# A change to a kernel

A Trainium2 kernel in raw Bass. Each change is traced through the code before it is run; then its result is given, and at the end why.

## The inputs

The reference program's inputs, by name, type and shape:

~~~text
x: float32 [4, 512, 512]
fside_BxS2xS2_0: float32 [4, 512, 512]
ctx_1024: float32 [4, 512, 256]
L0_attn_q_weight: float32 [512, 512]
L0_attn_k_weight: float32 [512, 512]
L0_attn_v_weight: float32 [512, 512]
L0_attn_o_weight: float32 [512, 512]
L0_attn_q_bias: float32 [512]
L0_attn_k_bias: float32 [512]
L0_attn_v_bias: float32 [512]
L0_attn_o_bias: float32 [512]
L0_ffn_router_w: float32 [8, 512]
L0_ffn_w1: float32 [2048, 512]
L0_ffn_b1: float32 [2048]
L0_ffn_w2: float32 [512, 2048]
L0_ffn_b2: float32 [512]
~~~

## The kernel

This version passes the check below. Parts that the changes do not touch are left out, as marked.

~~~python
from contextlib import ExitStack
import concourse.bass as bass
from concourse import mybir
F32, BF16, F16, U32 = mybir.dt.float32, mybir.dt.bfloat16, mybir.dt.float16, mybir.dt.uint32
ALU, ACT, AX = mybir.AluOpType, mybir.ActivationFunctionType, mybir.AxisListType
RMAX = bass.bass_isa.ReduceOp.max
P = 128
B, S, D = 4, 512, 512
T = B * S
NT = T // P
CT = D // P
HEADS, DH = 32, 16
CHUNK = 64
NC = T // CHUNK
GH = 4
NG = HEADS // GH
NI = B * NG
# ... lines 18 to 23 stand in the diff
HALVES = ((0, 0), (0, 1), (1, 0))
E, CAP, FF = 8, 128, 2048
SLOTS = E * CAP
ST = SLOTS // P
FT = FF // P
FFH = D // 2
EPS = 1e-6
Q8 = 127.0
RING = 4
MROW = 48
# ... lines 34 to 36 left out
ROW_UNIT = 2.0 ** 12
QK_TOP = 2.0 ** 12
QK_BOUND = 1400.0 * QMAX
class Own:
    def __init__(self, eng, sem):
        self.eng, self.sem, self.n = eng, sem, 0
    def __call__(self, ins):
        self.n += 1
        ins.then_inc(self.sem, 1)
        self.eng.wait_ge(self.sem, self.n)
def decoder_kernel(nc, x, fside, ctxw, wq, wk, wv, wo, wt, brows, router, w1, b1, w2, b2, out):
    ctx = ExitStack()
    with ctx:
        def sb(name, shape, dt=F32):
            return ctx.enter_context(nc.sbuf_tensor(name, shape, dt))
        def sem(name):
            return ctx.enter_context(nc.semaphore(name))
        def dram(name, shape, dt=F32):
            return nc.dram_tensor(name, shape, dt, kind="Internal").ap()
        slab = [sb(f"slab{i}", [P, 8192]) for i in range(5)]
        WB = sb("WB", [P, 4, CT, D], BF16)
        X = slab[0][:, :].rearrange("p (t d) -> p t d", d=D)
        HT = slab[1][:, :].rearrange("p (b c t) -> p b c t", b=B, c=CT)
        QT = slab[2][:, 0:4096].bitcast(BF16).rearrange("p (b c t) -> p b c t", b=B, c=CT)
        QTF = slab[2][:, 0:4096].bitcast(BF16)
# ... lines 62 to 67 left out
        V = slab[4][:, :].rearrange("p (b g k c) -> p b g k c", b=B, g=NG, k=KB)
# ... lines 69 to 74 left out
        QP = slab[2][:, 4096:6144].bitcast(F16).rearrange("p (r h q) -> p r h q", r=RING, h=2)
        KP = slab[2][:, 6144:8192].bitcast(F16).rearrange("p (r h q) -> p r h q", r=RING, h=2)
        identh = slab[2][:, 0:64].bitcast(F16)
        PROB = slab[3][:, :].rearrange("p (k h q) -> p k h q", k=KB, h=GH)
        CTX = slab[1][:, :].rearrange("p (g q) -> p g q", q=S)
        H2 = slab[1][:, :].rearrange("p (t d) -> p t d", d=D)
        DIN = (D, FFH)
        def tiles(n, lo, width, dt=F32):
            a = slab[n][:, lo:lo + (width * 4 if dt == F32 else width * 2)]
            a = a if dt == F32 else a.bitcast(dt)
            return a.rearrange("p (t d) -> p t d", t=4)
        def turned(n, lo, w):
            return slab[n][:, lo:lo + w * 2].bitcast(BF16).rearrange("p (i t) -> p i t", i=w // P)
        LSTEPS = 2 * B
# ... lines 89 to 126 left out
        EARLY = NI - RING
        ROWS_A = (B - 1) * NG * GH
        WOT = sb("WOT", [P, CT, D])
        HB = sb("HB", [P, 4, D])
        SWV, SWO = sb("SWV", [P, D]), sb("SWO", [P, D])
        identf, ones = sb("identf", [P, P]), sb("ones", [P, P])
        identb = sb("identb", [P, P], BF16)
        LWM = [HB[:, 0], HB[:, 1]]
        CXS = HB[:, 0:2]
        VST = HB[:, 2:4].rearrange("p r (k h c) -> p r k h c", k=KB, h=GH)
        stats = sb("stats", [P, NT, 6])
        mv = sb("mv", [P, NT, 2])
        ve, rstd, half = sb("ve", [P, NT]), sb("rstd", [P, NT]), sb("half", [P, NT])
        sw, swi, wamax = sb("sw", [P, 4, CT]), sb("swi", [P, 4, CT]), sb("wamax", [P, CT])
        brow = sb("brow", [4, D])
        hot = sb("hot", [P, S], BF16)
        PARTS = 3 * NC // B
        COMB, GROUP = HB[0:8, 0, 0:64].bitcast(BF16), HB[0:4, 0, 128:256]
# ... lines 145 to 150 stand in the diff
        MS = SWV[:, 128:144].bitcast(F16)
        MS_PARTS = MS.rearrange("p (a c n) -> p c a n", a=2, c=2)
        MT = SWV[0:32, 0:128].bitcast(F16).rearrange("p (a q) -> p a q", a=2)
        rnd = sb("rnd", [P, 4])
        below = rnd[:, 2:4]
        bound, bounds, qk_scale = sb("bound", [P, 4]), sb("bounds", [P, 4]), sb("qk_scale", [P, 4])
        lr, ls, lsi = sb("lr", [P, CT]), sb("ls", [P, CT]), sb("lsi", [P, CT])
        roots = small["mx"][:, 2 * CT:4 * CT].rearrange("p (a i) -> p a i", a=2)
        lmax = small["mx"][:, 0:2 * CT].rearrange("p (a i) -> p a i", a=2)
        lsc = [small["sc"][:, 2 * CT * c:2 * CT * (c + 1)].rearrange("p (a i) -> p a i", a=2) for c in range(2)]
        lin = [small["inv"][:, 2 * CT * c:2 * CT * (c + 1)].rearrange("p (a i) -> p a i", a=2) for c in range(2)]
# ... lines 162 to 178 left out
        TOP, IDX = route(NT, E), route(NT, E, dt=U32)
# ... lines 180 to 191 left out
        dest, row, tile = (route(NT, dt=U32) for _ in range(3))
# ... lines 193 to 196 left out
        sid, src = route(ST, dt=U32), route(ST, dt=U32)
        RWRAW = route(D)
        LGT = route(S)
        assert at[0] <= 4096
        b1col = sb("b1col", [P, FT])
        fsum = small["cmax"][:, 0:3]
        fsumb = small["cmax"][:, 15:16]
        spare = small["cmax"][:, 16:17]
        ftop = small["cmax"][:, 3:6]
        froot = small["cmax"][:, 6:8]
        fbound = small["cmax"][:, 8:10]
        fw = small["cmax"][:, 10:12]
        fback1, fhid, fback2 = (small["cmax"][:, n:n + 1] for n in (12, 13, 14))
        b2row = WOT[:, 0]
        YR = WOT[:, 1:3]
        PS = ctx.enter_context(nc.psum_tensor("PS", [P, 8, 512], F32))
        WTRB = PS[:, 4:6, :].rearrange("p a b -> p (a b)").bitcast(BF16).rearrange("p (i o) -> p i o", i=CT)
        QKS = [dram(f"{n}_split", [3, NI, 2 * DH, 2, S], F16) for n in "qk"]
        pick = [small[n][0:4, :] for n in ("mx", "cmax", "pw")]
        CBX = [t.rearrange("p (c r) -> p c r", c=CT) for t in (slab[3][:, 7680:8192], slab[4][:, 5376:5888])]
        CBT = small["mn"][:, :].rearrange("p (c n) -> p c n", c=CT)
        DEN = dram("denominators", [NI * GH, S])
        BCN = B * CT * (S // CHUNK)
        def bc(ap):
            return ap.unsqueeze(2).broadcast_to([P, ap.shape[1], CHUNK])
        def by_chain(ap):
            return ap.rearrange("p (a b t) -> p a b t", a=2, b=2)
        def by_chunk(ap):
# ... lines 225 to 231 stand in the diff
        x_in = [sem(f"x_in{b}") for b in range(B)]
        w_in = [sem(f"w_in{m}") for m in range(4)]
        b_in, wt_in, dgi_ready, hot_ready, swi_ready, swi_out = (
            sem(n) for n in ("b_in", "wt_in", "dgi_ready", "hot_ready", "swi_ready", "swi_out"))
        hot_mm, dgo_ready = sem("hot_mm"), sem("dgo_ready")
        dve_own, pool_own = sem("dve_own"), sem("pool_own")
        consts = sem("consts")
        sw_ready, w_scaled, wi_ready, wb_tr, wb_out = (
            sem(n) for n in ("sw_ready", "w_scaled", "wi_ready", "wb_tr", "wb_out"))
        ve_ready, rstd_ready, rows_ready, rows_tr, rows_out = (
# ... lines 242 to 247 stand in the diff
        bound_ready, bounds_ready, scale_ready, kp_ready, identh_ready = (
            sem(n) for n in ("bound_ready", "bounds_ready", "scale_ready", "kp_ready", "identh_ready"))
        split_out = [sem(f"split_out{r}") for r in range(3)]
        v_mm, v_scaled = sem("v_mm"), sem("v_scaled")
        qk_in = [sem(f"qk_in{r}") for r in range(RING)]
        s_ready, s_free, ms_ready, mt_ready, mt_copied = (
            sem(n) for n in ("s_ready", "s_free", "ms_ready", "mt_ready", "mt_copied"))
        mrow_in = [sem("mrow_in0"), sem("mrow_in1")]
        st_ready, probs, vst_ready, pv_done, cx_copied = (
            sem(n) for n in ("st_ready", "probs", "vst_ready", "pv_done", "cx_copied"))
        cx_out = [sem("cx_out0"), sem("cx_out1")]
        den_in = [sem("den_in0"), sem("den_in1")]
        rd_ready, rb_mm = sem("rd_ready"), sem("rb_mm")
        norm_done = sem("norm_done")
        o_mm, o_scaled, x1_done = (sem(n) for n in ("o_mm", "o_scaled", "x1_done"))
        lw_in = [sem(f"lw_in{n}") for n in range(4)]
        l_xabs, l_wabs, l_h2, l_max, l_maxt, l_ratio, l_root, l_roots, l_row, l_xs, l_scale, l_xscaled, l_scaled, l_xq, l_wq, l_qt, l_rowt, l_out = (
            sem("l_" + n) for n in ("xabs", "wabs", "h2", "max", "maxt", "ratio", "root", "roots", "row", "xs", "scale", "xscaled", "scaled", "xq", "wq", "qt",
                                    "rowt", "out"))
        l_wmax, l_mm, l_h, l_silu = sem("l_wmax"), sem("l_mm"), sem("l_h"), sem("l_silu")
        x2_done, x2_out, w1_in, w2_in, b12_in, rw_in = (
            sem(n) for n in ("x2_done", "x2_out", "w1_in", "w2_in", "b12_in", "rw_in"))
        lgt_ready, logit_tr, wt_out, rwt_ready, logit_mm, lg_ready, lg_exp = (
            sem(n) for n in ("lgt_ready", "logit_tr", "wt_out", "rwt_ready", "logit_mm", "lg_ready", "lg_exp"))
        oh_ready, cum_ready, any_ready, rank_ready, place_ready, slot_mm, same_ready, tot_mm, tot_ready = (
            sem(n) for n in ("oh_ready", "cum_ready", "any_ready", "rank_ready", "place_ready", "slot_mm", "same_ready",
                             "tot_mm", "tot_ready"))
        sid_ready = sem("sid_ready")
        xg_in = [sem(f"xg_in{t}") for t in range(ST)]
        sq_ready, b1_ready, f_mm, f_sum, f_top, f_scales, wt_lo, x_lo, gelu_done, hid_lo = (
            sem(n) for n in ("sq_ready", "b1_ready", "f_mm", "f_sum", "f_top", "f_scales", "wt_lo", "x_lo", "gelu_done", "hid_lo"))
        f1_mm, gelu_out, f2_mm, y_ready, y_out = (sem(n) for n in ("f1_mm", "gelu_out", "f2_mm", "y_ready", "y_out"))
        def steps(eng, body):
            for i in range(RING):
                body(i, i)
            with eng.Fori(1, NI // RING - 1) as n:
                for r in range(RING):
                    body(n * RING + r, r)
            for i in range(NI - RING, NI):
                body(i, i % RING)
# ... lines 288 to 291 left out
        SBANKS = (0, 2)
# ... lines 293 to 307 left out
        def pairs(i, lo=0, hi=8):
            for n in range(lo, hi):
# ... lines 310 to 317 left out
        def _(sp):
# ... lines 319 to 329 left out
            sp.dma_start(brow[:, :], brows).then_inc(b_in, 16)
            for m in (2, 3):
                sp.wait_ge(wi_ready, m - 1)
# ... lines 333 to 341 left out
            def store_split(u):
                sp.wait_ge(qk_l, u + 1)
                half, m, o = u // 8, u % 2, u % 8 // 2
                for slot, part in enumerate((Q_PARTS, K_PARTS)[m]):
                    sp.dma_start(QKS[m][slot].rearrange("(b g) x h q -> (g x h) b q", b=B)[P * o:P * o + P, 2 * half:2 * half + 2],
                                 SPLIT[:, u % 3, part].rearrange("p (b q) -> p b q", b=2)).then_inc(split_out[u % 3], 16)
            for u in range(NT):
                store_split(u)
                if u == 4:
                    sp.wait_ge(kp_ready, 1)
# ... lines 352 to 366 left out
            def send_context(i, r):
                sp.wait_ge(cx_copied, i + 1)
                g = (i - r % 2) // 2 if isinstance(i, int) else (i - r % 2) * S
                for h in range(GH):
                    p0 = 64 * (r % 2) + DH * h
                    dst = CTX[p0:p0 + DH, g] if isinstance(i, int) else slab[1][p0:p0 + DH, bass.ds((i - r % 2) * (S // 2), S)]
                    sp.dma_start(dst, CXS[32 * h:32 * h + DH, r % 2]).then_inc(cx_out[r % 2], 16)
                sp.dma_start(DEN[bass.ds(i * GH, GH)], CXS[DH:P:32, r % 2]).then_inc(cx_out[r % 2], 16)
            def body(i, r):
                if exists(i + 3):
                    wait(sp, st_ready, 16 * i)
                    load_qk(i + 3, (r + 3) % RING)
                if exists(i + 1):
                    send_maxima(i + 1, r + 1)
                if not (isinstance(i, int) and i == 0):
                    send_context(i - 1, (r - 1) % RING)
# ... lines 383 to 386 left out
            send_context(NI - 1, RING - 1)
# ... lines 388 to 399 left out
            sp.dma_start(b2row, b2.unsqueeze(0).broadcast_to([P, D])).then_inc(b12_in, 16)
# ... lines 401 to 405 left out
            sp.wait_ge(logit_mm, B)
# ... lines 407 to 409 left out
        def _(pool):
# ... lines 411 to 415 left out
            nc.gpsimd.memset(ones[:, :], 1.0).then_inc(consts, 1)
            own(nc.gpsimd.memset(rnd[:, 0:1], ROUND))
            nc.gpsimd.memset(rnd[:, 1:2], -ROUND).then_inc(consts, 1)
            def diagonal(dst, scale, signal):
                nc.gpsimd.tensor_tensor(dst.rearrange("p (o q) -> p o q", q=P),
                                        identf[:, :].unsqueeze(1).broadcast_to([P, CT, P]),
                                        scale.unsqueeze(2).broadcast_to([P, CT, P]), ALU.mult).then_inc(signal, 1)
# ... lines 423 to 430 left out
            def inv_std(lo, hi, k):
                pool.wait_ge(ve_ready, k)
                r, v, h = (by_chain(a[:, :])[:, :, lo:hi] for a in (rstd, ve, half))
                nc.gpsimd.tensor_tensor(r, v, h, ALU.pow).then_inc(rstd_ready, 1)
            def quantise(k):
                pool.wait_ge(tm_ready, k)
                nc.gpsimd.partition_all_reduce(tmaxb[:, :], tm[:, :], P, RMAX).then_inc(tmax_ready, 1)
            pool.wait_ge(consts, 3)
            weight_diagonals(0)
            weight_diagonals(1)
            inv_std(0, 2, 1)
            pool.wait_ge(bound_ready, 1)
            nc.gpsimd.partition_all_reduce(bounds[:, :], bound[:, :], P, RMAX).then_inc(bounds_ready, 1)
# ... lines 444 to 452 stand in the diff
                wait(pool, pv_done, KB * (i - 1))
                src = slab[4][:, bass.ds(i * (KB * 64), KB * 64)].rearrange("p (k h j) -> p k h j", k=KB, h=GH)
                for k in range(KB):
                    ins = nc.gpsimd.tensor_copy(VST[:, r % 2, k, :, 0:DH], src[:, k])
                ins.then_inc(vst_ready, 1)
                if isinstance(i, int) and i in (EARLY, EARLY + 1):
                    n = 64 * (i - EARLY)
                    nc.gpsimd.tensor_copy(SPREAD.rearrange("p (r j) -> p r j", j=DH)[:, n:n + 64],
                                          identf[:, n:n + 64].unsqueeze(2).broadcast_to([P, 64, DH])).then_inc(consts, 1)
            steps(pool, body)
            pool.wait_ge(rb_mm, B * CT)
# ... lines 464 to 494 left out
            own(nc.gpsimd.iota(LGT[:, 0:P].bitcast(U32), pattern=[[1, P]], base=0, channel_multiplier=0))
            own(nc.gpsimd.tensor_copy(iotap, LGT[:, 0:P].bitcast(U32)))
# ... lines 497 to 500 left out
            for h in range(2):
                own(nc.gpsimd.tensor_copy(later[:, h].rearrange("p (t e) -> p t e", e=E),
                                          same.unsqueeze(1).broadcast_to([P, 2 * NT, E])))
# ... lines 504 to 514 left out
            pool.wait_ge(x2_out, 16 * B)
# ... lines 516 to 526 left out
        def _(dve):
# ... lines 528 to 530 left out
            def weight(m):
                dve.wait_ge(w_in[m], 16)
                own(nc.vector.tensor_reduce(wamax[:, :], WR[:, m % 2], AX.X, ALU.max, apply_absolute_value=True))
                own(nc.vector.tensor_scalar(sw[:, m], wamax[:, :], 1.0 / QMAX, 1e-9, ALU.mult, ALU.max))
                nc.vector.reciprocal(swi[:, m], sw[:, m]).then_inc(sw_ready, 1)
            def statistics(lo, hi):
                for t in range(lo, hi):
                    ins = nc.vector.bn_stats(stats[:, t], X[:, t])
                own(ins)
            def moments(lo, hi):
                for t in range(NT):
                    if lo <= t // KB % 2 < hi:
                        ins = nc.vector.bn_aggr(mv[:, t], stats[:, t])
                own(ins)
                nc.vector.tensor_scalar(by_chain(ve[:, :])[:, :, lo:hi], by_chain(mv[:, :, 1])[:, :, lo:hi], LN_EPS, None,
                                        ALU.add).then_inc(ve_ready, 1)
            def moments_of(b):
# ... lines 548 to 550 left out
                nc.vector.tensor_scalar(ve[:, KB * b:KB * b + KB], mv[:, KB * b:KB * b + KB, 1], LN_EPS, None,
                                        ALU.add).then_inc(ve_ready, 1)
            def normal_rows(k, tiles, first=0):
                for n, t in enumerate(tiles, first):
                    if n >= 4:
                        dve.wait_ge(rows_tr, NT * (k - 1) + n - 3)
                    nc.vector.tensor_scalar(HB[:, n % 4], X[:, t], mv[:, t, 0:1], rstd[:, t:t + 1],
                                            ALU.subtract, ALU.mult).then_inc(rows_ready, 1)
            def extremes(b):
                lo, hi = b * BCN // B, (b + 1) * BCN // B
                _, v = quantised(lo, hi)
                nc.vector.tensor_reduce(small["mx"][:, lo:hi], v, AX.X, ALU.max)
                own(nc.vector.tensor_reduce(small["mn"][:, lo:hi], v, AX.X, ALU.min))
            def bound_of_scores():
# ... lines 565 to 567 left out
                own(nc.vector.tensor_reduce(qk_scale[0:4, 0:1], brow[:, :], AX.X, ALU.max, apply_absolute_value=True))
                nc.vector.tensor_scalar(bound[0:4, 2:4], identf[0:4, 0:2], qk_scale[0:4, 0:1], None,
                                        ALU.mult).then_inc(bound_ready, 1)
            def scales_of_scores():
                dve.wait_ge(bounds_ready, 1)
                own(nc.vector.scalar_tensor_tensor(bounds[:, 0:2], bounds[:, 0:2], QK_BOUND, bounds[:, 2:4], ALU.mult, ALU.add))
                nc.vector.scalar_tensor_tensor(qk_scale[:, 2:3], bounds[:, 0:1], QK_TOP ** -2.0, bounds[:, 1:2], ALU.mult,
                                               ALU.mult).then_inc(scale_ready, 1)
                own(nc.vector.reciprocal(bounds[:, 2:4], bounds[:, 0:2]))
                own(nc.vector.tensor_scalar(qk_scale[:, 0:2], bounds[:, 2:4], QK_TOP, None, ALU.mult))
            def chunk_bias_parts(k, ps, scale, part, first=0):
                y = CBY[:, first:first + part.shape[1]]
                dve.wait_ge(cb_ready, k)
                own(nc.vector.tensor_tensor(y, ps, scale, ALU.mult))
                for g in range(2):
                    own(nc.vector.tensor_copy(part, y))
                    ins = nc.vector.scalar_tensor_tensor(part if g else y, part, below[:, g:g + 1], y, ALU.mult, ALU.add)
                    if g == 0:
                        own(ins)
                ins.then_inc(cbp_ready, 1)
# ... lines 588 to 593 stand in the diff
                own(nc.vector.tensor_tensor(flat["mn"], flat["cbias"], flat["mn"], ALU.subtract))
                own(nc.vector.tensor_tensor(flat["cmax"], flat["mx"], flat["mn"], ALU.max))
# ... lines 596 to 623 stand in the diff
                                            s0i[:, :].rearrange("p (b n) -> p b n", b=B).unsqueeze(1).broadcast_to(
                                                [P, CT, B, NC // B]), ALU.mult))
                nc.vector.tensor_copy(CBX[k - 1].rearrange("p c (b g n) -> p (c b) g n", b=B, g=4),
                                      flat["mn"].rearrange("p (c n) -> p c n", n=NC // B).unsqueeze(2).broadcast_to(
                                          [P, CT * B, 4, NC // B]))
                for n, m in enumerate(((0, 1, 2), (3,))[k - 1]):
                    ins = nc.vector.tensor_scalar(pick[n].rearrange("p (b g n) -> p b g n", b=B, g=4),
# ... lines 631 to 652 stand in the diff
            dve.wait_ge(hot_mm, 2)
            nc.vector.tensor_copy(hot[:, :], PS[:, 7, :]).then_inc(hot_ready, 1)
            nc.vector.tensor_copy(below[:, :], PS[:, 6, 0:2]).then_inc(hot_ready, 1)
            for b in range(B):
                dve.wait_ge(x_in[b], 16)
                statistics(KB * b, KB * b + KB)
                if b < 2:
# ... lines 660 to 668 stand in the diff
                extremes(b)
            def bias_parts():
                dve.wait_ge(swi_out, 3)
                chunk_bias_parts(1, PS[:, 5:7], SWI[:, 0:2], CBP[:, 0:2])
                chunk_bias_parts(1, PS[:, 7:8], SWI[:, 2:3], CBP[:, 2:3], 2)
            quantise(1, bias_parts)
            for m in range(2):
                ins = nc.vector.tensor_tensor(AQ[:, m], s0[:, :].unsqueeze(1).broadcast_to([P, CT, NC]),
                                              sw[:, m].unsqueeze(2).broadcast_to([P, CT, NC]), ALU.mult)
# ... lines 678 to 681 left out
            def rest(u):
                dve.wait_ge(qk_h, u + 1)
                nc.vector.tensor_tensor(SPLIT[:, u % 3, 1], XF[u % 3], SPLIT[:, u % 3, 0], ALU.subtract).then_inc(qk_l, 1)
            for u in range(NT):
# ... lines 686 to 689 left out
                ps = PS[:, qk_banks(u):qk_banks(u) + 2].rearrange("p a (n k) -> p (a n) k", k=CHUNK)
                nc.vector.tensor_tensor(by_chunk(XF[u % 3]), ps, bc(AQ[:, m, o, 16 * half:16 * half + 16]),
# ... lines 692 to 701 left out
            def maxima(i, r):
                for j, ahead, x, n in pairs(i):
                    ring, bank = (r + ahead) % RING, SBANKS[x % 2]
                    dve.wait_ge(s_ready, 8 * j + x + 1)
                    nc.vector.tensor_reduce(NM[:, ring].rearrange("p (a x) -> p a x", a=2)[:, :, x], PS[:, bank:bank + 2, :], AX.X,
                                            ALU.max, negate=True).then_inc(s_free, 1)
                    if x == 7:
# ... lines 709 to 711 left out
                        nc.vector.tensor_scalar(MS_PARTS[:, 0], nm, 1.0 / ROW_UNIT, None, ALU.mult).then_inc(ms_ready, 1)
                        dve.wait_ge(ms_ready, 2 * j + 1)
                        nc.vector.scalar_tensor_tensor(MS_PARTS[:, 1], nm, 1.0 / ROW_UNIT, MS_PARTS[:, 0], ALU.mult,
                                                       ALU.subtract).then_inc(ms_ready, 1)
                    if n == TURN_STEP and exists(i + 1):
                        turned_maxima(i + 1, (r + 1) % RING)
                if isinstance(i, int) and i == NI - 2:
                    turned_maxima(i + 1, (r + 1) % RING)
# ... lines 720 to 726 left out
            for n in range(B * CT):
                if n == 0:
                    dve.wait_ge(den_in[0], 16)
                    nc.vector.reciprocal(RECIP[0:ROWS_A], DENS[0:ROWS_A]).then_inc(rd_ready, 1)
                if n == 2 * CT:
                    dve.wait_ge(den_in[1], 16)
                    nc.vector.reciprocal(RECIP[ROWS_A:P], DENS[ROWS_A:P]).then_inc(rd_ready, 1)
# ... lines 734 to 738 left out
            def bias_parts():
                dve.wait_ge(swi_out, 4)
                chunk_bias_parts(2, PS[:, 7:8], SWIO.unsqueeze(1), CBPO.unsqueeze(1))
            quantise(2, bias_parts)
            def residual(t):
                dve.wait_ge(o_scaled, t + 1)
                nc.vector.tensor_tensor(X[:, t], X[:, t], HB[:, t % 4], ALU.add).then_inc(x1_done, 1)
# ... lines 746 to 764 left out
            def largest_of_tiles(dst, a, signal):
                own(nc.vector.tensor_tensor(a[:, 0:2], a[:, 0:2], a[:, 2:4], ALU.max))
                nc.vector.tensor_tensor(dst, a[:, 0], a[:, 1], ALU.max).then_inc(signal, 1)
# ... lines 768 to 787 left out
            def both_roots(n):
# ... lines 789 to 791 left out
                nc.vector.reciprocal(roots[:, 0, 0:ic], roots[:, 1, 0:ic]).then_inc(l_roots, 1)
# ... lines 793 to 798 left out
            def steps_of_rounding(n):
# ... lines 800 to 804 left out
                nc.vector.reciprocal(lin[c], lsc[c]).then_inc(l_scale, 1)
# ... lines 806 to 859 left out
            nc.vector.tensor_reduce(same, identf[:, :].rearrange("p (k e) -> p e k", e=E), AX.X, ALU.add).then_inc(same_ready, 1)
# ... lines 861 to 892 left out
            nc.vector.tensor_tensor(LG, LG, mxl.unsqueeze(2).broadcast_to([P, NT, E]), ALU.subtract).then_inc(lg_ready, 1)
# ... lines 894 to 942 left out
            nc.vector.tensor_scalar(src, SMETA[:, :, 0], -1.0, 0.0, ALU.add, ALU.max).then_inc(sid_ready, 1)
            own(nc.vector.tensor_reduce(SMETA[:, :, 1:4], slot[:, :, 2:RECORD].rearrange("p t (g k) -> p t g k", k=3), AX.X, ALU.add))
            own(nc.vector.tensor_scalar(cnt[:, 0:ST], SMETA[:, :, 0], 0.0, float(T + 1), ALU.is_equal, ALU.mult))
            nc.vector.scalar_tensor_tensor(sid, SMETA[:, :, 0], -1.0, cnt[:, 0:ST], ALU.add, ALU.add).then_inc(sid_ready, 1)
# ... lines 947 to 957 left out
            def low(k):
                raw, hi, lo = piece(k)
                dve.wait_ge(wt_out, k + 1)
                nc.vector.scalar_tensor_tensor(lo, raw, fw[:, k // 4:k // 4 + 1], hi, ALU.mult, ALU.subtract).then_inc(wt_lo, 1)
            low(0)
            low(1)
            def low_rows(t):
                dve.wait_ge(rows_out, 2 * NT + t + 1)
                nc.vector.tensor_tensor(XGT[:, 1, :, P * t:P * t + P], PS[:, 6 + t % 2].rearrange("p (c q) -> p c q", c=CT),
                                        XGT[:, 0, :, P * t:P * t + P], ALU.subtract).then_inc(x_lo, 1)
            for t in range(ST):
                dve.wait_ge(xg_in[t], 16)
                dve.wait_ge(rows_tr, 2 * NT + t - 3)
                nc.vector.tensor_scalar(HB[:, t % 4], XG[:, t], SMETA[:, t, 2:3], SMETA[:, t, 3:4],
                                        ALU.subtract, ALU.mult).then_inc(rows_ready, 1)
# ... lines 973 to 982 left out
            own(nc.vector.reciprocal(fback2, froot[:, 1:2]))
# ... lines 984 to 986 left out
            for n in range(2 * FT):
                h, j = n // FT, n % FT
                dve.wait_ge(gelu_out, n + 1)
                nc.vector.scalar_tensor_tensor(HID[h][:, 1, j], HB[:, n % 4], fhid, HID[h][:, 0, j], ALU.mult,
                                               ALU.subtract).then_inc(hid_lo, 1)
                if n in (6, 8, 10, 12):
                    low(n // 2 + 1)
            for t in range(ST):
                dve.wait_ge(f2_mm, t + 1)
                own(nc.vector.scalar_tensor_tensor(YR[:, t % 2], PS[:, 4 + t % 2], fback2, b2row, ALU.mult, ALU.add))
                nc.vector.scalar_tensor_tensor(XG[:, t], YR[:, t % 2], SMETA[:, t, 1:2], XG[:, t], ALU.mult,
                                               ALU.add).then_inc(y_ready, 1)
        @block.tensor
        def _(pe):
            pe.wait_ge(consts, 2)
            pe.wait_ge(dve_own, 1)
            def weight(m):
                pe.wait_ge(wi_ready, m + 1)
                pe.wait_ge(wb_out, m)
                for o in range(CT):
                    for i in range(CT):
                        ins = nc.tensor.transpose(WTRB[:, i, P * o:P * o + P], WI[:, m % 2, o, P * i:P * i + P], identb[:, :])
                ins.then_inc(wb_tr, 1)
            pe.wait_ge(consts, 4)
            pe.wait_ge(dve_own, 3)
            nc.tensor.matmul(PS[:, 7, :].rearrange("p (j c) -> p j c", c=CHUNK),
                             COMB,
                             identb[0:8, 0:8].unsqueeze(2).broadcast_to([8, 8, CHUNK]), start=True,
# ... lines 1015 to 1029 left out
            weight(0)
            weight(1)
# ... lines 1032 to 1034 left out
            weight(2)
            weight(3)
            pe.wait_ge(wb_out, 4)
            for m in range(3):
                pe.wait_ge(dgi_ready, m + 1)
                nc.tensor.matmul(PS[:, m, :], ones[:, :], DGI[:, m], start=True, stop=True).then_inc(swi_ready, 1)
            pe.wait_ge(dg_ready, 2)
            for n in range(2):
                nc.tensor.matmul(PS[:, 4 + n, :], ones[:, :], DGS[:, n], start=True, stop=True).then_inc(swrow_ready, 1)
            def chunk_bias(k, first, banks):
                pe.wait_ge(cbt_ready, k)
                for n, bank in enumerate(banks):
                    m = first + n
                    for i in range(CT):
                        nc.tensor.matmul(PS[:, bank, :], CBX[k - 1][:, i], WT3[:, m, i] if m < 3 else WOT[:, i],
                                         start=i == 0, stop=False)
                    ins = nc.tensor.matmul(PS[:, bank, :], pick[n], brow[:, :], start=False, stop=True)
                ins.then_inc(cb_ready, 1)
            pe.wait_ge(swi_out, 1)
            pe.wait_ge(wt_in, 64)
            pe.wait_ge(b_in, 16)
            pe.wait_ge(swi_out, 3)
            chunk_bias(1, 0, (5, 6, 7))
            pe.wait_ge(hot_ready, 2)
            pe.wait_ge(q_dve, 1)
            for u in range(NT):
                half, m, o = u // 8, u % 2, u % 8 // 2
                if u == 8:
                    pe.wait_ge(q_dve, 2)
                    pe.wait_ge(q_act, 1)
# ... lines 1065 to 1089 left out
            def scores(i, r, lo, hi):
                for j, ahead, x, n in pairs(i, lo, hi):
                    ring, bank = (r + ahead) % RING, SBANKS[x % 2]
                    if x == 0:
                        pe.wait_ge(qk_in[ring], j * (64 // RING) + (64 - 64 // RING * ring))
                    wait(pe, s_free, 8 * j + x - 1)
                    p, t = x // 4, x % 4
                    for a in range(2):
                        rows = slice(LOW * a, LOW * a + MROW)
                        ins = nc.tensor.matmul(PS[:, bank + a, :], QP[rows, ring, p, P * t:P * t + P], KP[rows, ring, p, :],
# ... lines 1100 to 1115 left out
            def context(i, r, k, half):
# ... lines 1117 to 1121 left out
                cols = slice(S // 2 * half, S // 2 * half + S // 2)
# ... lines 1123 to 1171 left out
            pe.wait_ge(norm_done, B * CT)
            pe.wait_ge(dgo_ready, 1)
            pe.wait_ge(cx_copied, NI)
            nc.tensor.matmul(PS[:, 6, :], ones[:, :], DGO, start=True, stop=True).then_inc(swi_ready, 1)
            chunk_bias(2, 3, (7,))
            pe.wait_ge(q_dve, 3)
            for t in range(NT):
                if t == 8:
                    pe.wait_ge(q_dve, 4)
# ... lines 1181 to 1250 left out
            pe.wait_ge(l_h, 8 * B)
# ... lines 1252 to 1265 left out
            pe.wait_ge(lgt_ready, B)
# ... lines 1267 to 1271 left out
            nc.tensor.matmul(PS[:, 1, 1:2], ones[:, :], fsum[:, 1:2], start=True, stop=True)
            nc.tensor.matmul(PS[:, 1, 0:1], ones[:, :], fsum[:, 0:1], start=True, stop=False)
            nc.tensor.matmul(PS[:, 1, 0:1], ones[:, :], fsumb, start=False, stop=True).then_inc(f_mm, 1)
# ... lines 1275 to 1281 left out
            for h in range(2):
                ins = nc.tensor.matmul(PS[:, 5, 0:2 * NT * E], totals[:, h:h + 1].broadcast_to([P, P]), later[:, h], start=False,
# ... lines 1284 to 1289 left out
            nc.tensor.matmul(PS[:, 7, 0:NT], rank_totals[0:NT, 0:1].broadcast_to([NT, P]), strict[0:NT], start=False,
# ... lines 1291 to 1298 left out
            nc.tensor.matmul(PS[:, 4, 0:1], ones[:, :], fsum[:, 2:3], start=True, stop=True).then_inc(f_mm, 1)
            norm(3, ST // 2)
            pe.wait_ge(x_lo, ST // 2)
            for n in range(2 * FT):
# ... lines 1303 to 1311 left out
                for i in range(CT):
                    for a, b in HALVES:
                        ins = nc.tensor.matmul(PS[:, n % 4], W1T[:, a, i, P * j:P * j + P], XGT[:, b, i, S * h:S * h + S],
# ... lines 1315 to 1328 left out
        def _(act):
            def weight(m):
                act.wait_ge(wb_tr, m + 1)
                nc.scalar.activation(WB[:, m], WTRB, ACT.Copy).then_inc(wb_out, 1)
            def turned_rows(n, dst, bank):
                act.wait_ge(rows_tr, n + 1)
                nc.scalar.activation(dst, PS[:, bank].rearrange("p (c q) -> p c q", c=CT), ACT.Copy).then_inc(rows_out, 1)
# ... lines 1336 to 1338 left out
            def round_weight(m):
                act.wait_ge(sw_ready, m + 1)
                if m:
                    act.wait_ge(wi_ready, m)
                for o in range(CT):
                    nc.scalar.activation(WTMP[:, o], WR[:, m % 2, o], ACT.Identity, bias=rnd[:, 0:1],
                                         scale=swi[:, m, o:o + 1]).then_inc(w_scaled, 1)
                act.wait_ge(w_scaled, CT * (m + 1))
                if m >= 2:
                    act.wait_ge(wb_tr, m - 1)
                nc.scalar.activation(WI[:, m % 2], WTMP[:, :, :], ACT.Identity, bias=rnd[:, 1:2]).then_inc(wi_ready, 1)
# ... lines 1350 to 1357 stand in the diff
                                             scale=scale[:, q:q + 1] if scale else 1.0).then_inc(q_step, 1)
                    count_q[0] += hi - lo
                    act.wait_ge(q_step, count_q[0])
                nc.scalar.activation(a, a, ACT.Identity, bias=rnd[:, 1:2]).then_inc(q_step, 1)
                count_q[0] += 1
                act.wait_ge(q_step, count_q[0])
                for q in range(lo, hi):
                    part, _ = quantised(q, q + 1)
                    ins = nc.scalar.activation(QTF[:, CHUNK * q:CHUNK * q + CHUNK], part, ACT.Copy,
                                               scale=small["pws"][:, q:q + 1])
# ... lines 1368 to 1372 left out
            weight(0)
            weight(1)
            norm(1, range(NT))
            round_weight(2)
            round_weight(3)
            weight(2)
            weight(3)
            act.wait_ge(swi_ready, 3)
            nc.scalar.activation(SWI, PS[:, 0:3], ACT.Copy).then_inc(swi_out, 1)
            for n, row in enumerate((SWV, SWO)):
# ... lines 1383 to 1388 stand in the diff
                    act.wait_ge(split_out[u % 3], 48 * (u // 3))
                nc.scalar.activation(SPLIT[:, u % 3, 0], XF[u % 3], ACT.Copy).then_inc(qk_h, 1)
            act.wait_ge(scale_ready, 1)
            score_scale = act.alloc_register("score_scale")
            act.load(score_scale, qk_scale[0:1, 2:3].bitcast(mybir.dt.int32))
            act.wait_ge(qk_l, NT)
            for r in range(3):
                act.wait_ge(split_out[r], 48 * len(range(r, NT, 3)))
            def copy_context(i, r):
                act.wait_ge(pv_done, KB * i + KB)
                wait(act, cx_out[r % 2], 40 * (i - r % 2))
                nc.scalar.activation(CXS[:, r % 2], PS[:, 6, :], ACT.Copy).then_inc(cx_copied, 1)
            def body(i, r):
                for t in range(16):
# ... lines 1403 to 1406 left out
                    nc.scalar.activation(PROB[:, k, 2 * a + p], PS[:, st_bank(t), :], ACT.Exp,
                                         scale=score_scale).then_inc(probs, 1)
                    if t == 7 and not (isinstance(i, int) and i == 0):
                        copy_context(i - 1, (r - 1) % RING)
            steps(act, body)
            copy_context(NI - 1, RING - 1)
            act.wait_ge(swi_ready, 4)
            nc.scalar.activation(SWIO, PS[:, 6, :], ACT.Copy).then_inc(swi_out, 1)
# ... lines 1415 to 1433 left out
            for n in range(LSTEPS):
# ... lines 1435 to 1442 left out
                for t in range(4):
                    nc.scalar.activation(LW[c][a][:, t], LW[c][a][:, t], ACT.Identity, bias=rnd[:, 0:1],
                                         scale=lin[c][:, 1, t:t + 1]).then_inc(l_scaled, 1)
                act.wait_ge(l_scaled, 4 * n + 4)
                nc.scalar.activation(LWQ[c][a], LW[c][a], ACT.Identity, bias=rnd[:, 1:2]).then_inc(l_wq, 1)
                act.wait_ge(l_rowt, n + 1)
                nc.scalar.activation(ROWW[c], PS[:, 4 * c], ACT.Copy).then_inc(l_out, 1)
                xi = xin(n)
                for t in range(4):
                    nc.scalar.activation(xi[:, t], xi[:, t], ACT.Identity, bias=rnd[:, 0:1],
                                         scale=lin[c][:, 0, t:t + 1]).then_inc(l_xscaled, 1)
                act.wait_ge(l_xscaled, 4 * n + 4)
                nc.scalar.activation(LXQ[c][a], xi, ACT.Identity, bias=rnd[:, 1:2]).then_inc(l_xq, 1)
                for k, dst in ((1, LWT), (0, LXT)):
                    ps = PS[:, 4 * c + 2 * (1 - k):4 * c + 2 * (1 - k) + 2].rearrange("p a b -> p (a b)").bitcast(BF16)
                    act.wait_ge(l_qt, 2 * n + 2 - k)
                    nc.scalar.activation(dst[c][a], ps[:, 0:4 * width(n)].rearrange("p (i t) -> p i t", t=S),
                                         ACT.Copy).then_inc(l_out, 1)
            nc.scalar.activation(spare, rnd[:, 0:1], ACT.Exp, scale=0.0).then_inc(lg_exp, 1)
# ... lines 1462 to 1470 left out
            for k in range(4):
                nc.scalar.activation(W1T[:, 0, :, D * k:D * k + D], WRAW1[:, :, D * k:D * k + D], ACT.Copy,
                                     scale=fw[:, 0:1]).then_inc(wt_out, 1)
            act.wait_ge(x2_done, B)
# ... lines 1475 to 1478 left out
            act.wait_ge(x2_out, 16 * B)
# ... lines 1480 to 1482 left out
            for n in range(2 * FT):
# ... lines 1484 to 1490 left out
                nc.scalar.activation(HB[:, n % 4], PS[:, n % 4], ACT.Gelu, bias=b1col[:, j:j + 1],
                                     scale=fback1).then_inc(gelu_done, 1)
                act.wait_ge(gelu_done, n + 1)
                nc.scalar.activation(HID[h][:, 0, j], HB[:, n % 4], ACT.Copy, scale=fhid).then_inc(gelu_out, 1)
                if n in (1, 3, 5, 7):
                    k = n // 2
                    act.wait_ge(f_scales, 3)
                    nc.scalar.activation(W2T[:, 0, 4 * k:4 * k + 4], WRAW2[:, 4 * k:4 * k + 4], ACT.Copy,
                                         scale=fw[:, 1:2]).then_inc(wt_out, 1)
# ... lines 1500 to 1527 left out
~~~

## The check

Each version is built for the chip and then run in the instruction-level simulator with its race detector on. The run must end, and the outputs must be finite and agree with the reference within bounds. A version can fail by a data race, a semaphore race, a deadlock, NaN or inf, wrong values, a read of memory that it has not written, or a refusal by the build. The simulator fills memory that was never written with NaN and refuses most reads of bytes that still belong to an earlier tile. The race detector takes semaphore waits and drains, with what follows from them, as order. Queue order serves between TensorE's matmuls and transposes, except in the row-tile case below; on another engine it does not order a compute instruction's write after an earlier compute instruction's read, whatever the distance. It also counts as data races, when nothing orders them, two engines on one PSUM bank and 32-partition quadrant, reads included; two matmuls from different row tiles of one tiling mode into one bank and quadrant; and two Pool instructions in which different Q7 cores both read or both write the same 16 partitions, the cores being counted from each operand's start partition. A wait on an engine's compute instruction covers its earlier compute instructions. Most reads of SBUF or PSUM bytes last written under another tensor's name are refused, padding included.

## Change 1, to the kernel above

~~~diff
--- before.py
+++ after.py
@@ -18,6 +18,7 @@
 KB = S // P
 QMAX = 7.0
 ROUND = 12582912.0
+MANTISSA, EXPONENT = 0x7FFFFF, 2.0 ** 23
 LN_EPS = 1e-5
 W_TOP, H_TOP = 2.0 ** 14, 2.0 ** 15
 X_NORM = 23.0
@@ -145,6 +146,7 @@
         small = {n: sb(n, [P, CT * NC]) for n in ("mx", "mn", "cbias", "cmax", "ind", "pw", "inv", "pws", "sc")}
         tm, tmaxb, s0, s0i = sb("tm", [P, NC]), sb("tmaxb", [P, NC]), sb("s0", [P, NC]), sb("s0i", [P, NC])
         s0col = sb("s0col", [P, NT])
+        top_bits = sb("top_bits", [P, NC], U32)
         AQ = sb("AQ", [P, 2, CT, NC])
         CBY = HB[:, 0:3]
         NM = SWV[:, 144:144 + 16 * RING].rearrange("p (r n) -> p r n", r=RING)
@@ -225,7 +227,8 @@
             return ap.rearrange("p (n k) -> p n k", k=CHUNK)
         def over_channels(ap):
             return ap[:, :].rearrange("p (b c n) -> p c b n", b=B, c=CT)
-        Q_HALF, Q_DVE, Q_ACT = 64, 100, 28
+        Q_HALF, Q_DVE, Q_ACT = 64, 92, 36
+        PASSES = ("bias", "scale", "round", "back")
         def quantised(lo, hi):
             a = slab[1][:, CHUNK * lo:CHUNK * hi]
             return a, by_chunk(a)
@@ -242,6 +245,7 @@
             sem(n) for n in ("ve_ready", "rstd_ready", "rows_ready", "rows_tr", "rows_out"))
         tm_ready, tmax_ready, qs_ready, q_dve, q_act, q_step = (
             sem(n) for n in ("tm_ready", "tmax_ready", "qs_ready", "q_dve", "q_act", "q_step"))
+        qb_ready = sem("qb_ready")
         cbt_ready, dg_ready, swrow_ready, cb_ready, cbp_ready, ab_ready = (
             sem(n) for n in ("cbt_ready", "dg_ready", "swrow_ready", "cb_ready", "cbp_ready", "ab_ready"))
         qk_mm, qk_scaled, qk_h, qk_l = (sem(n) for n in ("qk_mm", "qk_scaled", "qk_h", "qk_l"))
@@ -444,9 +448,6 @@
             weight_diagonals(2)
             weight_diagonals(3)
             quantise(1)
-            pool.wait_ge(swi_ready, 3)
-            pool.wait_ge(swrow_ready, 2)
-            nc.gpsimd.memset(KP[:, :, :, :], ROW_UNIT).then_inc(kp_ready, 1)
             pool.wait_ge(v_scaled, NT)
             own(nc.gpsimd.memset(VST[:, :, :, :, DH:32], 1.0))
             def body(i, r):
@@ -588,6 +589,12 @@
             def quantise(k, bias_parts):
                 s = small
                 flat = {n: s[n][:, :] for n in s}
+                def each_tile(ap):
+                    return ap[:, :].rearrange("p (b n) -> p b n", b=B).unsqueeze(2).broadcast_to([P, B, CT, NC // B])
+                def four(ap):
+                    return ap[:, :].rearrange("p (b c n) -> p b c n", b=B, c=CT)
+                def bits(name):
+                    return s[name][:, :].bitcast(U32)
                 own(nc.vector.tensor_tensor(flat["sc"], flat["mx"], flat["mn"], ALU.add))
                 own(nc.vector.tensor_scalar(flat["cbias"], flat["sc"], 0.5, None, ALU.mult))
                 own(nc.vector.tensor_tensor(flat["mx"], flat["mx"], flat["cbias"], ALU.subtract))
@@ -596,28 +603,13 @@
                 nc.vector.tensor_reduce(tm[:, :].rearrange("p (b n) -> p b n", b=B),
                                         s["cmax"][:, :].rearrange("p (b c n) -> p b n c", b=B, c=CT), AX.X,
                                         ALU.max).then_inc(tm_ready, 1)
-                own(nc.vector.memset(flat["pw"], 2.0 ** -7))
+                nc.vector.tensor_scalar(flat["ind"], flat["cbias"], -1.0, None, ALU.mult).then_inc(qb_ready, 1)
+                own(nc.vector.tensor_scalar(bits("pw"), bits("cmax"), 23, None, ALU.logical_shift_right))
+                own(nc.vector.tensor_scalar(bits("mx"), bits("cmax"), MANTISSA, None, ALU.bitwise_and))
                 if k == 1:
                     scales_of_scores()
                 dve.wait_ge(tmax_ready, k)
-                def each_tile(ap):
-                    return ap[:, :].rearrange("p (b n) -> p b n", b=B).unsqueeze(2).broadcast_to([P, B, CT, NC // B])
-                def four(ap):
-                    return ap[:, :].rearrange("p (b c n) -> p b c n", b=B, c=CT)
-                own(nc.vector.tensor_copy(four(s["mx"]), each_tile(tmaxb)))
-                def passes(j, dst):
-                    return nc.vector.scalar_tensor_tensor(flat[dst], flat["cmax"], 2.0 ** (7 - j), flat["mx"],
-                                                          ALU.mult, ALU.is_gt)
-                own(passes(0, "ind"))
-                for j in range(7):
-                    now, other = ("ind", "sc")[j % 2], ("sc", "ind")[j % 2]
-                    if j < 6:
-                        passes(j + 1, other)
-                    own(nc.vector.scalar_tensor_tensor(flat["pw"], flat[now], 1.0, flat["pw"], ALU.add, ALU.mult))
                 own(nc.vector.tensor_scalar(s0[:, :], tmaxb[:, :], 1.0 / QMAX, None, ALU.mult))
-                own(nc.vector.tensor_tensor(four(s["sc"]), four(s["pw"]), each_tile(s0), ALU.mult))
-                own(nc.vector.tensor_scalar(flat["sc"], flat["sc"], 1e-9, None, ALU.max))
-                own(nc.vector.reciprocal(flat["inv"], flat["sc"]))
                 own(nc.vector.tensor_scalar(s0[:, :], s0[:, :], 1e-9, None, ALU.max))
                 own(nc.vector.reciprocal(s0i[:, :], s0[:, :]))
                 own(nc.vector.tensor_tensor(flat["mn"].rearrange("p (c b n) -> p c b n", b=B, c=CT), over_channels(s["cbias"]),
@@ -631,22 +623,39 @@
                                                   s0i[0:4, :].rearrange("p (b n) -> p b n", b=B).unsqueeze(2).broadcast_to(
                                                       [4, B, 4, NC // B]), identf[0:4, m:m + 1], None, ALU.mult)
                 ins.then_inc(cbt_ready, 1)
-                own(nc.vector.tensor_scalar(flat["ind"], flat["cbias"], -1.0, None, ALU.mult))
+                own(nc.vector.tensor_scalar(tm[:, :].bitcast(U32), tmaxb[:, :].bitcast(U32), 23, None, ALU.logical_shift_right))
+                own(nc.vector.tensor_scalar(top_bits[:, :], tmaxb[:, :].bitcast(U32), MANTISSA, None, ALU.bitwise_and))
+                own(nc.vector.tensor_tensor(four(s["inv"]), four(s["pw"]).bitcast(U32), each_tile(tm).bitcast(U32), ALU.subtract))
+                own(nc.vector.tensor_tensor(four(s["sc"]), four(s["mx"]).bitcast(U32), each_tile(top_bits), ALU.is_gt))
+                own(nc.vector.tensor_tensor(flat["sc"], flat["sc"], flat["inv"], ALU.add))
+                own(nc.vector.tensor_scalar(flat["sc"], flat["sc"], -7.0, EXPONENT, ALU.max, ALU.mult))
+                own(nc.vector.tensor_scalar(bits("inv"), flat["sc"], 127.0 * EXPONENT, None, ALU.add))
+                own(nc.vector.tensor_scalar(tm[:, :], tmaxb[:, :], 1.0 / QMAX, None, ALU.mult))
+                own(nc.vector.tensor_tensor(four(s["sc"]), four(s["inv"]), each_tile(tm), ALU.mult))
+                own(nc.vector.tensor_scalar(flat["sc"], flat["sc"], 1e-9, None, ALU.max))
+                own(nc.vector.reciprocal(flat["inv"], flat["sc"]))
                 nc.vector.tensor_tensor(four(s["pws"]), four(s["sc"]), each_tile(s0i), ALU.mult).then_inc(qs_ready, 1)
                 dve.wait_ge(qs_ready, k)
-                for lo, hi in ((0, Q_HALF), (Q_HALF, Q_DVE)):
+                def one_pass(kind, lo, hi):
                     part, v = quantised(lo, hi)
-                    own(nc.vector.tensor_tensor(v, v, bc(s["cbias"][:, lo:hi]), ALU.subtract))
-                    own(nc.vector.tensor_tensor(v, v, bc(s["inv"][:, lo:hi]), ALU.mult))
-                    own(nc.vector.tensor_scalar(part, part, ROUND, ROUND, ALU.add, ALU.subtract))
-                    nc.vector.tensor_tensor(by_chunk(QTF[:, CHUNK * lo:CHUNK * hi]), v, bc(s["pws"][:, lo:hi]),
-                                            ALU.mult).then_inc(q_dve, 1)
-                    if lo == 0:
-                        bias_parts()
+                    if kind == "bias":
+                        own(nc.vector.tensor_tensor(v, v, bc(s["cbias"][:, lo:hi]), ALU.subtract))
+                    if kind == "scale":
+                        own(nc.vector.tensor_tensor(v, v, bc(s["inv"][:, lo:hi]), ALU.mult))
+                    if kind == "round":
+                        own(nc.vector.tensor_scalar(part, part, ROUND, ROUND, ALU.add, ALU.subtract))
+                    if kind == "back":
+                        nc.vector.tensor_tensor(by_chunk(QTF[:, CHUNK * lo:CHUNK * hi]), v, bc(s["pws"][:, lo:hi]),
+                                                ALU.mult).then_inc(q_dve, 1)
+                for kind in PASSES:
+                    one_pass(kind, 0, Q_HALF)
+                bias_parts()
                 for u in range(2):
                     ins = nc.vector.tensor_copy(s0col[64 * u:64 * u + 64, :],
                                                 s0[64 * u:64 * u + 64, :].rearrange("p (t u) -> p u t", u=2)[:, u])
                     own(ins)
+                for kind in PASSES:
+                    one_pass(kind, Q_HALF, Q_DVE)
             own(nc.vector.tensor_copy(COMB.rearrange("p (t j) -> p t j", j=8), identb[0:8, 0:8].unsqueeze(1).broadcast_to([8, 16, 8])))
             own(nc.vector.tensor_copy(GROUP.rearrange("p (b g j) -> p b g j", b=4, g=4),
                                       identf[0:4, 0:4].unsqueeze(1).unsqueeze(3).broadcast_to([4, 4, 4, 8])))
@@ -660,9 +669,9 @@
                     weight(b)
             bound_of_scores()
             moments(0, 2)
+            weight(2)
             dve.wait_ge(rstd_ready, 1)
             normal_rows(1, range(NT))
-            weight(2)
             weight(3)
             for b in range(B):
                 dve.wait_ge(rows_out, KB * (b + 1))
@@ -1350,8 +1359,10 @@
             def quantise(k):
                 lo, hi = Q_DVE, Q_DVE + Q_ACT
                 a, _ = quantised(lo, hi)
-                act.wait_ge(qs_ready, k)
+                act.wait_ge(qb_ready, k)
                 for bias, scale in ((small["ind"], None), (None, small["inv"])):
+                    if scale:
+                        act.wait_ge(qs_ready, k)
                     for q in range(lo, hi):
                         part, _ = quantised(q, q + 1)
                         nc.scalar.activation(part, part, ACT.Identity, bias=bias[:, q:q + 1] if bias else rnd[:, 0:1],
@@ -1383,6 +1394,8 @@
                 act.wait_ge(swrow_ready, n + 1)
                 nc.scalar.activation(row[:, :], PS[:, 4 + n], ACT.Copy).then_inc(swi_out, 1)
             quantise(1)
+            nc.scalar.activation(KP.rearrange("p r h q -> p (r h q)"), ones[:, 0:1].broadcast_to([P, RING * 2 * S]), ACT.Copy,
+                                 scale=ROW_UNIT).then_inc(kp_ready, 1)
             for u in range(NT):
                 act.wait_ge(qk_scaled, u + 1)
                 if u >= 3:
~~~

### Trace

1. Hunks in order.
- Constants `MANTISSA`, `EXPONENT` are added.
- `top_bits` is a new SBUF tensor [P, 32] U32, 128 bytes per partition.
- `Q_DVE, Q_ACT` go from 100, 28 to 92, 36. `PASSES` is new.
- Semaphore `qb_ready` is new.
- Pool loses two waits and the memset of `KP`.
- `quantise` on DVE: the helpers move up. The threshold loop is replaced by integer operations on `pw`, `mx`, `tm`, `top_bits`, `inv` and `sc`, most of them placed after the `cbt_ready` increment. The passes are split, and `s0col` is written between the two halves.
- `weight(2)` moves ahead of the wait on `rstd_ready`.
- ACT `quantise` starts its bias pass on `qb_ready` and waits on `qs_ready` before the scale pass.
- ACT writes `KP` and increments `kp_ready`.

2. Split of the chunks. B*CT*(S//CHUNK) = 4*4*8 = 128 = 92 + 36. DVE does 0..63 (`q_dve` 1) and 64..91 (`q_dve` 2), and ACT does 92..127 (`q_act`). PE at u == 8 waits `q_dve` 2 and `q_act` 1, which together cover 64..127. In ACT, `count_q` grows by 36, 36 and 1, from `hi - lo`. The counts follow the constants.

3. `KP` on ACT. Is every old user of those bytes finished? The Pool version waited `swi_ready` 3 and `swrow_ready` 2. ACT does `act.wait_ge(swi_ready, 3)`, then `act.wait_ge(swrow_ready, n + 1)` for n = 0, 1, then runs `quantise(1)`, so it holds both waits. `ones` was written by Pool before PE read it for `swi_ready`, and PE had waited on `consts` first. The output is 4*2*512 = 4096 F16 elements. The stride-0 source [P, 4096] is an ordinary read, and 1.0 * 4096 is exact in fp16. ACT may write SBUF.

4. Can the moved `kp_ready` deadlock? SP waits for it after `store_split(4)`, which needs `qk_l` 5 and therefore `qk_h` from ACT. ACT issues the `KP` write before its first `qk_h`, and that write waits on nothing from SP. Pool goes on to `v_scaled`, and the removed waits guarded only the removed memset. No cycle forms.

5. `weight(2)` moved. It waits `w_in[2]`, which SP loads after `wi_ready` 1. That needs `round_weight(0)` and `sw_ready` 1 from `weight(0)` in the earlier loop. Nothing there needs `rows_ready`. `wamax` is reused under `own` waits. This closes.

6. ACT's early bias pass. It reads `ind` and changes slab[1] columns from 64*92 on. `ind` is complete when `qb_ready` is incremented by its own writer. In the same call the new DVE code does not write `ind` again. The last DVE reads of those slab columns are the reductions in `extremes`, the second under `own`, before `quantise`. `inv` serves as scratch, but ACT reads it only after `act.wait_ge(qs_ready, k)`, behind the final reciprocal. No race appears.

7. `tm` reused for exponents. Pool's reduction reads `tm`, and DVE waits `tmax_ready` k before overwriting it. `top_bits` is written under `own` before its read. Each later step is `own`ed. Ordering is sound.

8. Arithmetic of the new power. The old code multiplied 2^-7 by 2 for each m in 1..7 with cmax*2^m > tmax. With exponents ec, et and mantissas mc, mt, the smallest such m is et-ec if mc > mt, else et-ec+1, so the power is 2^(ec-et+[mc>mt]), floored at -7. The new code forms the same number. Exponents are below 256 and mantissas below 2^23, exact in the fp32 ALU. (127+e)*2^23 has at most 8 significant bits, so the U32 result is exact. The Trainium skill (page on DVE scalar operands and raw-bit mode) says shifts and AND work on raw bits and an immediate is a raw pattern, so 23 and 0x7FFFFF fit. The formula is right if `pw` and `mx` still hold the exponent and mantissa when read.

9. Do they? The writes are `tensor_scalar(bits("pw"), bits("cmax"), 23, ...)` and `tensor_scalar(bits("mx"), bits("cmax"), MANTISSA, ...)`, before `tmax_ready`. The reads are `four(s["pw"]).bitcast(U32)` and `four(s["mx"]).bitcast(U32)`, after `ins.then_inc(cbt_ready, 1)`. Between them stands the loop writing `pick[n]`, where `pick = [small[n][0:4, :] for n in ("mx", "cmax", "pw")]`.
For k = 1, n runs 0, 1, 2. `pick[0]` is `mx` rows 0..3, `pick[1]` is `cmax` rows 0..3 and `pick[2]` is `pw` rows 0..3. The shape "(b g n)" is 4*4*8 = 128 columns, so the full width is overwritten. In the old code the threshold loop and the product with `pw` finished before these writes. In the new code the order is reversed.

10. Is it a race instead? The `pick` writes precede two `own`ed instructions on the same engine, and a wait on a later instruction covers earlier ones. The reads are ordered after the overwrite on every schedule. PE only reads `pick`, and DVE only reads `mx` and `pw` here. So the fault is in values alone.

11. Values on partitions 0..3, k = 1. `pick[2]` holds s0i * identf[0:4, 2], so rows 0, 1, 3 of `pw` are 0 and row 2 is s0i.
- Rows 0, 1, 3: 0 minus the exponent of tmax (near 128) is about -128. With the 0 or 1 added, the floor gives -7. The power is 2^-7 for every chunk, whatever its cmax. A chunk that should use power 1 is rounded at a step up to 128 times finer.
- Row 2: the bits of s0i (near 2.0, for example) are about 1.07e9. Times 2^23 this is about 9e15, which does not fit in U32. A saturated 0xFFFFFFFF would be a NaN as fp32, while a wrapped result would be an arbitrary finite scale. After that, `ALU.max` with 1e-9 either carries a NaN or replaces it. The Trainium skill does not say which for this conversion and max.

12. Consequence. `inv` and `pws` are wrong on 4 of 128 partitions, that is 16 of 512 channels (4 per CT block), for all chunks and for Q, K and V. The reference quantises them at the proper step, so on rows 0, 1 and 3 the inputs differ by up to about half a quantisation step. The values then pass through the scores, softmax and the router. For k = 2 only `mx` rows 0..3 are overwritten, by `pick[0]` with identf column 3. That gives a wrong comparison there, up to one power of two.

13. Rest of `quantise`. `s0col` is written between the halves from `s0`, which is final by then. `bias_parts` still follows the first half. `s["cbias"]` is intact for both halves. Nothing further is found.

14. Weighing. The overwrite of `mx` and `pw` through `pick` is certain on every schedule, and no race or cycle comes before it. The open point is whether row 2 of `pw` yields a NaN that survives the max, or finite but wrong scales. Finite results follow from a wrapped conversion, or from a max that drops NaN. A NaN needs both saturation and a propagating max. The forecast is finite wrong values, with NaN the near alternative.

Verdict before the run: it gives wrong values (chance of passing: 5 in 100).

### Result

The version produced NaN or inf.

~~~text
NonfiniteError: inv has 128 nan elements, 0.78125%
~~~

## Trying a fix

Step 9 found this fault, and step 11 its row 2: 128 NaN in `inv`, 0.78125% of 128 by 128, fit that one partition. Exponent and mantissa must outlive the `pick` writes; `inv` and `sc` are idle until their reads, for both k.

~~~diff
--- before.py
+++ after.py
@@ -605,6 +605,6 @@
                                         ALU.max).then_inc(tm_ready, 1)
                 nc.vector.tensor_scalar(flat["ind"], flat["cbias"], -1.0, None, ALU.mult).then_inc(qb_ready, 1)
-                own(nc.vector.tensor_scalar(bits("pw"), bits("cmax"), 23, None, ALU.logical_shift_right))
-                own(nc.vector.tensor_scalar(bits("mx"), bits("cmax"), MANTISSA, None, ALU.bitwise_and))
+                own(nc.vector.tensor_scalar(bits("inv"), bits("cmax"), 23, None, ALU.logical_shift_right))
+                own(nc.vector.tensor_scalar(bits("sc"), bits("cmax"), MANTISSA, None, ALU.bitwise_and))
                 if k == 1:
                     scales_of_scores()
@@ -626,6 +626,6 @@
                 own(nc.vector.tensor_scalar(tm[:, :].bitcast(U32), tmaxb[:, :].bitcast(U32), 23, None, ALU.logical_shift_right))
                 own(nc.vector.tensor_scalar(top_bits[:, :], tmaxb[:, :].bitcast(U32), MANTISSA, None, ALU.bitwise_and))
-                own(nc.vector.tensor_tensor(four(s["inv"]), four(s["pw"]).bitcast(U32), each_tile(tm).bitcast(U32), ALU.subtract))
-                own(nc.vector.tensor_tensor(four(s["sc"]), four(s["mx"]).bitcast(U32), each_tile(top_bits), ALU.is_gt))
+                own(nc.vector.tensor_tensor(four(s["inv"]), four(s["inv"]).bitcast(U32), each_tile(tm).bitcast(U32), ALU.subtract))
+                own(nc.vector.tensor_tensor(four(s["sc"]), four(s["sc"]).bitcast(U32), each_tile(top_bits), ALU.is_gt))
                 own(nc.vector.tensor_tensor(flat["sc"], flat["sc"], flat["inv"], ALU.add))
                 own(nc.vector.tensor_scalar(flat["sc"], flat["sc"], -7.0, EXPONENT, ALU.max, ALU.mult))
~~~

No `pick` tensor is read as bits any more, so all 128 partitions get the intended power in both calls. The last read of `sc` before its new write is complete under `own`, and the in-place steps keep four-byte elements at their own addresses. The earlier write of `inv` for k = 2 follows ACT's first quantise through `qk_h`. Nothing is allocated. A fault hidden behind the NaN remains possible, but the other steps point to a pass. Chance of passing: 88 in 100.

The patched version passed the check.

The pass confirms that the integer steps work once kept out of `mx` and `pw`; the patched version was not run on a chip. It cures the fault, adds no wait and gives up nothing of the change. The forecast's "No `pick` tensor is read as bits any more" is false: `bits("cmax")` still is, but before `pick[1]` is written.

## Why change 1 failed

A stored value is good only until the next write to its bytes under any alias, and waits cannot help where program order itself puts that write before the read. The original kernel used the same `pick`, but finished with `pw` and `mx` before writing it.

Saturation in `bits("inv")` is inferred from the NaN. The overwrite is in program order, so a chip would compute wrong scales too; whether its row 2 becomes NaN is not run.

The trace in hindsight. Steps 9 to 11 reached the cause. Step 14 went wrong in its weighing: "A NaN needs both saturation and a propagating max." The message names `inv`, an internal tensor and not an output, and `bits("inv")` is itself the fp32 tensor `inv`. Once saturated it holds NaN before `ALU.max` runs, so a NaN in that tensor needs the conversion alone. The message does not name the instruction, so it does not show what the max did. Ranking finite wrong values first rested on an unneeded second condition, although step 11 had already named 0xFFFFFFFF as NaN for row 2.

Step 7's "Ordering is sound" is true, and step 10 extends it to `pw` and `mx`, but both speak of order: whether the values survive until the read is the question that step 9 answers. The second damage named in step 12, `mx` rows 0 to 3 at k = 2, is gone from the patched version, because the mantissa is kept in `sc`.

To carry over. When a computation is moved past another write, list every alias of its scratch tensors, here `pick` over `mx`, `cmax` and `pw`, and check that none is written between the new producer and the read. If integer bits are built inside a float tensor, judge NaN from that write on, and not only at the output.
